# DLRM tower: one-hot table picks moved to a two-term float32r split, simpler pair placement without staging moves, and shallower buffering of the tables and gathered rows

A Trainium2 kernel in raw Bass, reviewed for correctness before it was run.

## The reference

~~~python
import numpy as np
import jax
import jax.numpy as jnp
def _softmax(x, axis=-1):
    return jax.nn.softmax(x, axis=axis)
def _gelu(x):
    return jax.nn.gelu(x, approximate=True)
def _silu(x):
    return jax.nn.silu(x)
def _sigmoid(x):
    return jax.nn.sigmoid(x)
def _layernorm(x, axis=-1, eps=1e-05):
    m = jnp.mean(x, axis=axis, keepdims=True)
    v = jnp.var(x, axis=axis, keepdims=True)
    return (x - m) / jnp.sqrt(v + eps)
def _scatter_add(tgt, idx, src, axis=0):
    return tgt.at[idx].add(src)
def _segment_sum(src, seg, n):
    return jax.ops.segment_sum(src, seg, n)
kernel_name = 'mk_dlrm_tower_d1_rec_r8_636a32'
def setup_inputs(seed: int=0):
    np.random.seed(seed)
    _w = jnp.asarray
    def _rec_inputs():
        import jax
        import jax.numpy as jnp
        _tk = jax.random.key(seed)
        dense_ctx = jax.random.normal(jax.random.fold_in(_tk, 190), (512, 16), jnp.float32)
        ids = jnp.stack([jax.random.randint(jax.random.fold_in(_tk, 200 + f), (512,), 0, v, jnp.int32) for f, v in enumerate([1250, 12500, 125000, 1000, 1000, 1250, 1250, 1000, 1000, 1250, 1250, 12500, 1000, 1000, 12500, 12500, 1000, 1250, 1250, 1000, 1000, 1250, 12500, 1250, 12500, 1250, 1000])], axis=1)
        tbl_0 = 0.05 * jax.random.normal(jax.random.fold_in(_tk, 500 + 0), (1250, 128), jnp.float32)
        tbl_1 = 0.05 * jax.random.normal(jax.random.fold_in(_tk, 500 + 1), (12500, 128), jnp.float32)
        tbl_2 = 0.05 * jax.random.normal(jax.random.fold_in(_tk, 500 + 2), (125000, 128), jnp.float32)
        tbl_3 = 0.05 * jax.random.normal(jax.random.fold_in(_tk, 500 + 3), (1000, 128), jnp.float32)
        tbl_4 = 0.05 * jax.random.normal(jax.random.fold_in(_tk, 500 + 4), (1000, 128), jnp.float32)
        tbl_5 = 0.05 * jax.random.normal(jax.random.fold_in(_tk, 500 + 5), (1250, 128), jnp.float32)
        tbl_6 = 0.05 * jax.random.normal(jax.random.fold_in(_tk, 500 + 6), (1250, 128), jnp.float32)
        tbl_7 = 0.05 * jax.random.normal(jax.random.fold_in(_tk, 500 + 7), (1000, 128), jnp.float32)
        tbl_8 = 0.05 * jax.random.normal(jax.random.fold_in(_tk, 500 + 8), (1000, 128), jnp.float32)
        tbl_9 = 0.05 * jax.random.normal(jax.random.fold_in(_tk, 500 + 9), (1250, 128), jnp.float32)
        tbl_10 = 0.05 * jax.random.normal(jax.random.fold_in(_tk, 500 + 10), (1250, 128), jnp.float32)
        tbl_11 = 0.05 * jax.random.normal(jax.random.fold_in(_tk, 500 + 11), (12500, 128), jnp.float32)
        tbl_12 = 0.05 * jax.random.normal(jax.random.fold_in(_tk, 500 + 12), (1000, 128), jnp.float32)
        tbl_13 = 0.05 * jax.random.normal(jax.random.fold_in(_tk, 500 + 13), (1000, 128), jnp.float32)
        tbl_14 = 0.05 * jax.random.normal(jax.random.fold_in(_tk, 500 + 14), (12500, 128), jnp.float32)
        tbl_15 = 0.05 * jax.random.normal(jax.random.fold_in(_tk, 500 + 15), (12500, 128), jnp.float32)
        tbl_16 = 0.05 * jax.random.normal(jax.random.fold_in(_tk, 500 + 16), (1000, 128), jnp.float32)
        tbl_17 = 0.05 * jax.random.normal(jax.random.fold_in(_tk, 500 + 17), (1250, 128), jnp.float32)
        tbl_18 = 0.05 * jax.random.normal(jax.random.fold_in(_tk, 500 + 18), (1250, 128), jnp.float32)
        tbl_19 = 0.05 * jax.random.normal(jax.random.fold_in(_tk, 500 + 19), (1000, 128), jnp.float32)
        tbl_20 = 0.05 * jax.random.normal(jax.random.fold_in(_tk, 500 + 20), (1000, 128), jnp.float32)
        tbl_21 = 0.05 * jax.random.normal(jax.random.fold_in(_tk, 500 + 21), (1250, 128), jnp.float32)
        tbl_22 = 0.05 * jax.random.normal(jax.random.fold_in(_tk, 500 + 22), (12500, 128), jnp.float32)
        tbl_23 = 0.05 * jax.random.normal(jax.random.fold_in(_tk, 500 + 23), (1250, 128), jnp.float32)
        tbl_24 = 0.05 * jax.random.normal(jax.random.fold_in(_tk, 500 + 24), (12500, 128), jnp.float32)
        tbl_25 = 0.05 * jax.random.normal(jax.random.fold_in(_tk, 500 + 25), (1250, 128), jnp.float32)
        tbl_26 = 0.05 * jax.random.normal(jax.random.fold_in(_tk, 500 + 26), (1000, 128), jnp.float32)
        _rk = jax.random.fold_in(_tk, 7)
        W_top1 = 0.0521996 * jax.random.normal(jax.random.fold_in(_tk, 801), (367, 512), jnp.float32)
        W_top2 = 0.0441942 * jax.random.normal(jax.random.fold_in(_tk, 802), (512, 256), jnp.float32)
        W_top3 = 0.0625 * jax.random.normal(jax.random.fold_in(_tk, 803), (256, 1), jnp.float32)
        b_top1 = jnp.zeros((512,), jnp.float32)
        b_top2 = jnp.zeros((256,), jnp.float32)
        return (dense_ctx, ids, tbl_0, tbl_1, tbl_2, tbl_3, tbl_4, tbl_5, tbl_6, tbl_7, tbl_8, tbl_9, tbl_10, tbl_11, tbl_12, tbl_13, tbl_14, tbl_15, tbl_16, tbl_17, tbl_18, tbl_19, tbl_20, tbl_21, tbl_22, tbl_23, tbl_24, tbl_25, tbl_26, W_top1, b_top1, W_top2, b_top2, W_top3)
    dense_ctx, ids, tbl_0, tbl_1, tbl_2, tbl_3, tbl_4, tbl_5, tbl_6, tbl_7, tbl_8, tbl_9, tbl_10, tbl_11, tbl_12, tbl_13, tbl_14, tbl_15, tbl_16, tbl_17, tbl_18, tbl_19, tbl_20, tbl_21, tbl_22, tbl_23, tbl_24, tbl_25, tbl_26, W_top1, b_top1, W_top2, b_top2, W_top3 = _rec_inputs()
    def _L0_rec_setup():
        import jax, jax.numpy as jnp
        import numpy as np
        NUM_FEATURES = 27
        EMBED_DIM = 128
        BATCH = 4096
        key = jax.random.key(seed)
        inputs = jax.random.normal(key, (BATCH, NUM_FEATURES, EMBED_DIM), dtype=jnp.float32)
        return {'inputs': inputs}
    _L0_rec_all = _L0_rec_setup()
    _L0_rec_in = {k: v for k, v in _L0_rec_all.items() if k in ()}
    del _L0_rec_all
    return {'dense_ctx': dense_ctx, 'ids': ids, 'tbl_0': tbl_0, 'tbl_1': tbl_1, 'tbl_2': tbl_2, 'tbl_3': tbl_3, 'tbl_4': tbl_4, 'tbl_5': tbl_5, 'tbl_6': tbl_6, 'tbl_7': tbl_7, 'tbl_8': tbl_8, 'tbl_9': tbl_9, 'tbl_10': tbl_10, 'tbl_11': tbl_11, 'tbl_12': tbl_12, 'tbl_13': tbl_13, 'tbl_14': tbl_14, 'tbl_15': tbl_15, 'tbl_16': tbl_16, 'tbl_17': tbl_17, 'tbl_18': tbl_18, 'tbl_19': tbl_19, 'tbl_20': tbl_20, 'tbl_21': tbl_21, 'tbl_22': tbl_22, 'tbl_23': tbl_23, 'tbl_24': tbl_24, 'tbl_25': tbl_25, 'tbl_26': tbl_26, 'W_top1': W_top1, 'b_top1': b_top1, 'W_top2': W_top2, 'b_top2': b_top2, 'W_top3': W_top3}
def reference(dense_ctx, ids, tbl_0, tbl_1, tbl_2, tbl_3, tbl_4, tbl_5, tbl_6, tbl_7, tbl_8, tbl_9, tbl_10, tbl_11, tbl_12, tbl_13, tbl_14, tbl_15, tbl_16, tbl_17, tbl_18, tbl_19, tbl_20, tbl_21, tbl_22, tbl_23, tbl_24, tbl_25, tbl_26, W_top1, b_top1, W_top2, b_top2, W_top3):
    import jax
    import jax.numpy as jnp
    def _L0_rec_ref(inputs):
        import jax, jax.numpy as jnp
        import numpy as np
        NUM_FEATURES = 27
        EMBED_DIM = 128
        BATCH = 4096
        interactions = jnp.einsum('bnd,bmd->bnm', inputs, inputs)
        n = inputs.shape[1]
        i, j = jnp.triu_indices(n, k=1)
        return interactions[:, i, j]
    e = jnp.stack([tbl_0[ids[:, 0]], tbl_1[ids[:, 1]], tbl_2[ids[:, 2]], tbl_3[ids[:, 3]], tbl_4[ids[:, 4]], tbl_5[ids[:, 5]], tbl_6[ids[:, 6]], tbl_7[ids[:, 7]], tbl_8[ids[:, 8]], tbl_9[ids[:, 9]], tbl_10[ids[:, 10]], tbl_11[ids[:, 11]], tbl_12[ids[:, 12]], tbl_13[ids[:, 13]], tbl_14[ids[:, 14]], tbl_15[ids[:, 15]], tbl_16[ids[:, 16]], tbl_17[ids[:, 17]], tbl_18[ids[:, 18]], tbl_19[ids[:, 19]], tbl_20[ids[:, 20]], tbl_21[ids[:, 21]], tbl_22[ids[:, 22]], tbl_23[ids[:, 23]], tbl_24[ids[:, 24]], tbl_25[ids[:, 25]], tbl_26[ids[:, 26]]], axis=1)
    z = _L0_rec_ref(e)
    z = z.reshape(z.shape[0], -1)
    h = jnp.concatenate([z, dense_ctx], axis=1)
    h = jnp.maximum(h @ W_top1 + b_top1, 0.0)
    h = jnp.maximum(h @ W_top2 + b_top2, 0.0)
    y = h @ W_top3
    return y
_drawn_inputs = setup_inputs
def setup_inputs(seed=0):
    import zlib
    import numpy as np
    out = dict(_drawn_inputs(seed))
    spreads = {'b_top1': (0.0, 0.1), 'b_top2': (0.0, 0.1)}
    factors = {}
    for name, (base, spread) in spreads.items():
        noise = np.random.default_rng([zlib.crc32(name.encode()), seed]).standard_normal(out[name].shape)
        drawn = base * np.exp(spread * noise) if base else spread * noise
        out[name] = jnp.asarray(drawn.astype(out[name].dtype))
    for name, factor in factors.items():
        out[name] = (out[name] * factor).astype(out[name].dtype)
    return out
~~~

## The kernel before

This version passed the check below.

~~~python
from contextlib import ExitStack
import concourse.bass as bass
from concourse import mybir
F32 = mybir.dt.float32
BF16 = mybir.dt.bfloat16
FP16 = mybir.dt.float16
I32 = mybir.dt.int32
U32 = mybir.dt.uint32
ALU = mybir.AluOpType
ACT = mybir.ActivationFunctionType
P = 128
QUAD = 32
QUADS = P // QUAD
BANK = 512
TGROUP = 4
PICK_ROWS = 8
PICKED = (3, 4, 7, 8, 12, 13, 16, 19)
def pair_place(lower, upper, features):
    half = (features + 1) // 2
    if upper >= half:
        q, row = upper - half, lower
    else:
        q, row = features - upper - half, features - upper + lower
    return q % QUADS, row, q // QUADS
def slot_order(features):
    return list(PICKED) + [t for t in range(features) if t not in PICKED]
def dlrm_tower(nc, ids, ids_picked, row_numbers, dense, picked, gathered, w1, b1, w2, b2, w3, out):
    K = len(picked)
    F = K + len(gathered)
    CHUNKS = ids.shape[1]
    DROWS, B = dense.shape[1:]
    D = gathered[0].shape[1]
    TILES, H1 = w1.shape[1:]
    H2 = w2.shape[2]
    OB1, OB2 = H1 // P, H2 // P
    PR = row_numbers.shape[0]
    BLOCKS = P // QUADS
    REGION = 2 * (BANK // P)
    REGIONS = BLOCKS // REGION
    HALF = (F + 1) // 2
    LOWS = HALF - 1
    assert D == P and B == CHUNKS * P == BANK and F <= QUAD - DROWS and OB1 == 4 and OB2 == 2
    assert F - HALF == LOWS and -(-LOWS // QUADS) == TILES
    GROUPS = [(a, min(a + TGROUP, F)) for a in range(K, F, TGROUP)]
    NG = len(GROUPS)
    with ExitStack() as ctx:
        def sb(name, shape, dt=F32):
            return ctx.enter_context(nc.sbuf_tensor(name, shape, dt))
        def ps(name, shape):
            return ctx.enter_context(nc.psum_tensor(name, shape, F32))
        def sem(name):
            return ctx.enter_context(nc.semaphore(name))
        idx = sb("idx", [P, CHUNKS, F - K], I32)
        rows = sb("rows", [P, CHUNKS, F - K, D])
        embT = sb("embT", [P, CHUNKS, BLOCKS, QUADS, QUAD])
        pairs = sb("pairs", [P, TILES, B])
        staged = sb("staged", [LOWS, 2, LOWS, P])
        ident = sb("ident", [P, P])
        w1_sb = sb("w1_sb", [P, TILES, H1])
        w2_sb = sb("w2_sb", [P, OB1, H2])
        w3_sb = sb("w3_sb", [P, OB2])
        b1_sb = sb("b1_sb", [P, OB1])
        b2_sb = sb("b2_sb", [P, OB2])
        h1 = sb("h1", [P, 2, OB1, P])
        h2 = sb("h2", [P, 2, OB2, P])
        y_sb = sb("y_sb", [1, B])
        rownum = sb("rownum", [PR, PICK_ROWS])
        table = sb("table", [PR, 3, PICK_ROWS, D])
        wanted = sb("wanted", [PR, 3, B], I32)
        wanted16 = sb("wanted16", [PR, 2, B], FP16)
        rest = sb("rest", [PR, 2, PICK_ROWS, D])
        low = sb("low", [PR, 2, PICK_ROWS, D], BF16)
        onehot = sb("onehot", [PR, 2, PICK_ROWS, B], BF16)
        def high_half(t):
            return t.bitcast(BF16).rearrange("p k (d two) -> p k d two", two=2)[:, :, :, 1]
        tp = [ps(f"tp{i}", [P, TGROUP, P]) for i in range(2)]
        gram = [ps(f"gram{i}", [P, REGION, P]) for i in range(2)]
        acc = [ps(f"acc{i}", [P, BANK]) for i in range(2)]
        s_ids = sem("s_ids")
        s_w1 = sem("s_w1")
        s_small = sem("s_small")
        s_dense = sem("s_dense")
        s_moved = sem("s_moved")
        s_y = sem("s_y")
        s_rownum = sem("s_rownum")
        s_table = [sem(f"s_table{i}") for i in range(3)]
        s_wanted = [sem(f"s_wanted{i}") for i in range(3)]
        s_gath = [[sem(f"s_gath{c}_{q}") for q in range(NG)] for c in range(CHUNKS)]
        s_zero = sem("s_zero")
        s_ident = sem("s_ident")
        s_padded = sem("s_padded")
        s_cleared = sem("s_cleared")
        s_wanted16 = sem("s_wanted16")
        s_onehot = sem("s_onehot")
        s_rest = sem("s_rest")
        s_low = sem("s_low")
        s_pick = sem("s_pick")
        s_pickout = sem("s_pickout")
        s_tp = sem("s_tp")
        s_emb = [sem(f"s_emb{i}") for i in range(2)]
        s_gram = sem("s_gram")
        s_pairs = [sem(f"s_pairs_{e}") for e in ("dve", "act")]
        s_h1 = sem("s_h1")
        s_h1out = [sem(f"s_h1out{i}") for i in range(2)]
        s_h2 = sem("s_h2")
        s_h2out = [sem(f"s_h2out{i}") for i in range(2)]
        s_yacc = sem("s_yacc")
        s_yout = sem("s_yout")
        def h1_bank(o):
            return acc[o][:, 0:P] if o < 2 else gram[o - 2][:, 0, :]
        def emb_out(copy, n):
            a, b = GROUPS[n % NG]
            return copy(embT[:, n // NG, :, :, a:b].rearrange("d g s t -> d s g t"),
                        tp[n % 2][:, 0:b - a, :].rearrange("d t (s g) -> d s g t", s=QUADS))
        def pairs_out(copy, c, h, quadrants):
            for s in quadrants:
                at = s * (F - 1) - 1
                b0 = s * BLOCKS + h * REGION
                copy(staged[:, c % 2, :, b0:b0 + REGION],
                     gram[h % 2][QUAD * s:QUAD * s + LOWS, :, at + 1:at + HALF].rearrange("p g u -> p u g"))
                for j in range(QUADS):
                    uppers = range(HALF + j, F, QUADS)
                    src = gram[h % 2][QUAD * s:QUAD * s + F, :, at + uppers[0]:at + uppers[-1] + 1:QUADS]
                    last = copy(pairs[QUAD * j:QUAD * j + F, 0:len(uppers), c * P + b0:c * P + b0 + REGION],
                                src.rearrange("p g r -> p r g"))
            return last
        block = ctx.enter_context(nc.Block())
        @block.sync
        def _(sp):
            def load_picked(i):
                if i >= 3:
                    sp.wait_ge(s_wanted16, i - 2)
                sp.dma_start(wanted[:, i % 3, :],
                             ids_picked[i:i + 1, :].to_broadcast([PR, B])).then_inc(s_wanted[i % 3], 16)
                if i >= 3:
                    sp.wait_ge(s_pick, i - 2)
                rows_of = picked[i].rearrange("(p k) d -> p k d", k=PICK_ROWS)
                cut = PR // 16 * 16
                for a, b in ((0, cut), (cut, PR)):
                    sp.dma_start(table[a:b, i % 3, :, :], rows_of[a:b]).then_inc(s_table[i % 3], 16)
            sp.dma_start(idx[:, :, :], ids).then_inc(s_ids, 16)
            sp.dma_start(rownum[:, :], row_numbers).then_inc(s_rownum, 16)
            for i in range(3):
                load_picked(i)
            sp.dma_start(w2_sb[:, :, :], w2).then_inc(s_small, 16)
            sp.dma_start(w3_sb[:, :], w3).then_inc(s_small, 16)
            sp.dma_start(b1_sb[:, :], b1).then_inc(s_small, 16)
            sp.dma_start(b2_sb[:, :], b2).then_inc(s_small, 16)
            for i in range(3, K):
                load_picked(i)
            sp.dma_start(w1_sb[:, :, :], w1).then_inc(s_w1, 16)
            sp.wait_ge(s_cleared, 1)
            for j in range(QUADS):
                top = QUAD * (j + 1)
                sp.dma_start(pairs[top - DROWS:top, 0, :], dense[j]).then_inc(s_dense, 16)
            def store_y(c):
                sp.wait_ge(s_yout, c + 1)
                sp.dma_start(out[c], y_sb[0:1, c * P:(c + 1) * P]).then_inc(s_y, 16)
            for c in range(CHUNKS):
                for e in range(2):
                    sp.wait_ge(s_pairs[e], REGIONS * (c + 1))
                for upper in range(LOWS, 0, -1):
                    j, row, r = pair_place(0, upper, F)
                    sp.dma_start(pairs[QUAD * j + row:QUAD * j + F, r, c * P:(c + 1) * P],
                                 staged[0:upper, c % 2, upper - 1, :]).then_inc(s_moved, 16)
                if c > 0:
                    store_y(c - 1)
            store_y(CHUNKS - 1)
            sp.wait_ge(s_y, 16 * CHUNKS)
        @block.gpsimd
        def _(pool):
            nc.gpsimd.memset(ident[:, :], 0.0).then_inc(s_zero, 1)
            pool.wait_ge(s_zero, 1)
            nc.gpsimd.affine_select(out=ident[:, :], in_=ident[:, :], compare_op=ALU.not_equal, fill=1.0,
                                    base=0, pattern=[[-1, P]], channel_multiplier=1).then_inc(s_ident, 1)
            pool.wait_ge(s_ids, 16)
            for c in range(CHUNKS):
                for q, (a, b) in enumerate(GROUPS):
                    for t in range(a - K, b - K):
                        pool.indirect_dma_start(
                            rows[:, c, t, :], None, gathered[t],
                            bass.IndirectOffsetOnAxis(ap=idx[:, c, t:t + 1].bitcast(U32), axis=0),
                        ).then_inc(s_gath[c][q], 16)
        @block.tensor
        def _(pe):
            def pick(i):
                pe.wait_ge(s_table[i % 3], 32 * (i // 3 + 1))
                if i >= 2:
                    pe.wait_ge(s_pickout, i - 1)
                for k in range(PICK_ROWS):
                    pe.wait_ge(s_onehot, i * PICK_ROWS + k + 1)
                    nc.tensor.matmul(acc[i % 2][:, :], high_half(table[:, i % 3])[:, k, :],
                                     onehot[:, i % 2, k, :], start=(k == 0), stop=False)
                pe.wait_ge(s_rest, i + 1)
                for k in range(PICK_ROWS):
                    nc.tensor.matmul(acc[i % 2][:, :], high_half(rest[:, i % 2])[:, k, :],
                                     onehot[:, i % 2, k, :], start=False, stop=False)
                pe.wait_ge(s_low, i + 1)
                for k in range(PICK_ROWS):
                    last = nc.tensor.matmul(acc[i % 2][:, :], low[:, i % 2, k, :],
                                            onehot[:, i % 2, k, :], start=False, stop=(k == PICK_ROWS - 1))
                last.then_inc(s_pick, 1)
            def transposes(n):
                c, q = n // NG, n % NG
                a, b = GROUPS[q]
                pe.wait_ge(s_gath[c][q], 16 * (b - a))
                if n >= 2:
                    pe.wait_ge(s_emb[n % 2], n // 2)
                for t in range(a, b):
                    last = nc.tensor.transpose(tp[n % 2][:, t - a, :], rows[:, c, t - K, :], ident[:, :])
                last.then_inc(s_tp, 1)
            def gram_region(c, h):
                n = c * REGIONS + h
                if h < 2 and c > 0:
                    pe.wait_ge(s_h1out[h], 2 * c)
                if n >= 2:
                    for e in range(2):
                        pe.wait_ge(s_pairs[e], n - 1)
                for i in range(REGION):
                    four = embT[:, c, h * REGION + i, :, :]
                    last = nc.tensor.matmul(
                        gram[h % 2][:, i, 0:QUADS * (F - 1)].rearrange("p (s n) -> p s n", s=QUADS),
                        four.rearrange("d s n -> d (s n)"), four[:, :, 1:F], start=True, stop=True)
                last.then_inc(s_gram, 1)
            def layer1(c, o):
                for r in range(TILES):
                    last = nc.tensor.matmul(h1_bank(o), w1_sb[:, r, o * P:(o + 1) * P],
                                            pairs[:, r, c * P:(c + 1) * P], start=(r == 0), stop=(r == TILES - 1))
                last.then_inc(s_h1, 1)
            def layer2(c):
                for o in range(OB2):
                    for i in range(OB1):
                        if i < 2:
                            pe.wait_ge(s_h1out[i], 2 * c + 1)
                        elif o == 0:
                            pe.wait_ge(s_h1out[i % 2], 2 * c + 2)
                        last = nc.tensor.matmul(acc[o][:, 0:P], w2_sb[:, i, o * P:(o + 1) * P],
                                                h1[:, c % 2, i, :], start=(i == 0), stop=(i == OB1 - 1))
                    last.then_inc(s_h2, 1)
            def layer3(c):
                for i in range(OB2):
                    pe.wait_ge(s_h2out[i], c + 1)
                    last = nc.tensor.matmul(acc[0][0:1, 0:P], w3_sb[:, i:i + 1], h2[:, c % 2, i, :],
                                            start=(i == 0), stop=(i == OB2 - 1))
                last.then_inc(s_yacc, 1)
            for i in range(K):
                pick(i)
                if i == 0:
                    pe.wait_ge(s_ident, 1)
                if i < NG:
                    transposes(i)
            pe.wait_ge(s_padded, 1)
            pe.wait_ge(s_pickout, K)
            for c in range(CHUNKS):
                for n in range(NG * c + (OB1 if c > 0 else NG), NG * (c + 1)):
                    transposes(n)
                for bank in range(2):
                    pe.wait_ge(s_emb[bank], (NG * (c + 1) + 1 - bank) // 2)
                for h in range(REGIONS):
                    gram_region(c, h)
                if c > 0:
                    layer2(c - 1)
                    layer3(c - 1)
                if c == 0:
                    pe.wait_ge(s_w1, 16)
                    pe.wait_ge(s_small, 64)
                    pe.wait_ge(s_dense, 16 * QUADS)
                for e in range(2):
                    pe.wait_ge(s_pairs[e], REGIONS * (c + 1))
                pe.wait_ge(s_moved, 16 * LOWS * (c + 1))
                if c > 0:
                    pe.wait_ge(s_yout, c)
                for o in range(OB1):
                    layer1(c, o)
                    if c + 1 < CHUNKS:
                        transposes(NG * (c + 1) + o)
            layer2(CHUNKS - 1)
            layer3(CHUNKS - 1)
        @block.vector
        def _(dve):
            def transposed(n):
                if n % 2 == 0 and n >= NG:
                    dve.wait_ge(s_tp, n + 1)
                    emb_out(nc.vector.tensor_copy, n).then_inc(s_emb[0], 1)
            def h1_block(c, o):
                dve.wait_ge(s_h1, c * OB1 + o + 1)
                nc.vector.tensor_scalar(h1[:, c % 2, o, :], h1_bank(o), b1_sb[:, o:o + 1], 0.0,
                                        ALU.add, ALU.max).then_inc(s_h1out[0], 1)
            def h2_block(c):
                dve.wait_ge(s_h2, c * OB2 + 1)
                nc.vector.tensor_scalar(h2[:, c % 2, 0, :], acc[0][:, 0:P], b2_sb[:, 0:1], 0.0,
                                        ALU.add, ALU.max).then_inc(s_h2out[0], 1)
            def y_row(c):
                dve.wait_ge(s_yacc, c + 1)
                nc.vector.tensor_copy(y_sb[0:1, c * P:(c + 1) * P], acc[0][0:1, 0:P]).then_inc(s_yout, 1)
            dve.wait_ge(s_rownum, 16)
            for i in range(K):
                dve.wait_ge(s_wanted16, i + 1)
                if i >= 2:
                    dve.wait_ge(s_pick, i - 1)
                for k in range(PICK_ROWS):
                    nc.vector.tensor_scalar(onehot[:, i % 2, k, :], wanted16[:, i % 2, :], rownum[:, k:k + 1],
                                            None, ALU.is_equal).then_inc(s_onehot, 1)
                dve.wait_ge(s_table[i % 3], 32 * (i // 3 + 1))
                nc.vector.tensor_tensor(rest[:, i % 2], table[:, i % 3], high_half(table[:, i % 3]),
                                        ALU.subtract).then_inc(s_rest, 1)
                dve.wait_ge(s_rest, i + 1)
                nc.vector.tensor_tensor(low[:, i % 2], rest[:, i % 2], high_half(rest[:, i % 2]),
                                        ALU.subtract).then_inc(s_low, 1)
                if i == 1:
                    nc.vector.memset(pairs[:, :, :], 0.0).then_inc(s_cleared, 1)
                if i == 2:
                    nc.vector.memset(embT[:, :, :, :, F:QUAD].rearrange("d c g s n -> d (c g s) n"),
                                     0.0).then_inc(s_padded, 1)
            dve.wait_ge(s_cleared, 1)
            dve.wait_ge(s_small, 64)
            for c in range(CHUNKS):
                for n in range(NG * c + (OB1 if c > 0 else NG), NG * (c + 1)):
                    transposed(n)
                for h in range(REGIONS):
                    dve.wait_ge(s_gram, c * REGIONS + h + 1)
                    pairs_out(nc.vector.tensor_copy, c, h, (0, 1)).then_inc(s_pairs[0], 1)
                if c > 0:
                    h2_block(c - 1)
                    y_row(c - 1)
                for o in range(OB1):
                    if o % 2 == 0:
                        h1_block(c, o)
                    if c + 1 < CHUNKS:
                        transposed(NG * (c + 1) + o)
            h2_block(CHUNKS - 1)
            y_row(CHUNKS - 1)
        @block.scalar
        def _(act):
            def transposed(n):
                if n % 2 == 1 or n < NG:
                    act.wait_ge(s_tp, n + 1)
                    emb_out(nc.scalar.copy, n).then_inc(s_emb[n % 2], 1)
            def h1_block(c, o):
                act.wait_ge(s_h1, c * OB1 + o + 1)
                nc.scalar.activation(h1[:, c % 2, o, :], h1_bank(o), ACT.Relu,
                                     bias=b1_sb[:, o:o + 1]).then_inc(s_h1out[1], 1)
            def h2_block(c):
                act.wait_ge(s_h2, c * OB2 + 2)
                nc.scalar.activation(h2[:, c % 2, 1, :], acc[1][:, 0:P], ACT.Relu,
                                     bias=b2_sb[:, 1:2]).then_inc(s_h2out[1], 1)
            def convert(i):
                act.wait_ge(s_wanted[i % 3], 16 * (i // 3 + 1))
                if i >= 2:
                    act.wait_ge(s_onehot, (i - 1) * PICK_ROWS)
                nc.scalar.copy(wanted16[:, i % 2, :], wanted[:, i % 3, :]).then_inc(s_wanted16, 1)
            convert(0)
            convert(1)
            for i in range(K):
                if i + 2 < K:
                    convert(i + 2)
                act.wait_ge(s_pick, i + 1)
                nc.scalar.copy(embT[:, :, :, :, i].rearrange("d c g s -> d c s g"),
                               acc[i % 2][:, :].rearrange("d (c s g) -> d c s g", c=CHUNKS, s=QUADS),
                               ).then_inc(s_pickout, 1)
                if i < NG:
                    transposed(i)
            act.wait_ge(s_cleared, 1)
            act.wait_ge(s_small, 64)
            for c in range(CHUNKS):
                for n in range(NG * c + (OB1 if c > 0 else NG), NG * (c + 1)):
                    transposed(n)
                for h in range(REGIONS):
                    act.wait_ge(s_gram, c * REGIONS + h + 1)
                    pairs_out(nc.scalar.copy, c, h, (2, 3)).then_inc(s_pairs[1], 1)
                if c > 0:
                    h2_block(c - 1)
                for o in range(OB1):
                    if o % 2 == 1:
                        h1_block(c, o)
                    if c + 1 < CHUNKS:
                        transposed(NG * (c + 1) + o)
            h2_block(CHUNKS - 1)
def kernel(**inputs):
    import numpy as np
    import concourse.bacc as bacc
    from concourse.bass_utils import run_bass_kernel_spmd
    ids, dense, w1 = inputs["ids"], inputs["dense_ctx"], inputs["W_top1"]
    B, F = ids.shape
    h1 = w1.shape[1]
    drows = dense.shape[1] // QUADS
    order = slot_order(F)
    slot_of = {t: n for n, t in enumerate(order)}
    tiles = pair_place(0, F - 1, F)[2] + 1
    placed = np.zeros((QUADS, QUAD, tiles, h1), w1.dtype)
    pair = 0
    for t in range(F):
        for u in range(t + 1, F):
            lower, upper = sorted((slot_of[t], slot_of[u]))
            placed[pair_place(lower, upper, F)] = w1[pair]
            pair += 1
    placed[:, QUAD - drows:, 0] = w1[pair:].reshape(QUADS, drows, h1)
    K = len(PICKED)
    picked_rows = inputs[f"tbl_{PICKED[0]}"].shape[0]
    laid = {
        "ids": ids[:, order[K:]].reshape(B // P, P, F - K).transpose(1, 0, 2),
        "ids_picked": ids[:, order[:K]].T,
        "row_numbers": np.arange(picked_rows, dtype=np.float32).reshape(-1, PICK_ROWS),
        "dense": dense.T.reshape(QUADS, drows, B),
        "w1": placed.reshape(P, tiles, h1),
        "b1": inputs["b_top1"].reshape(-1, P).T,
        "w2": inputs["W_top2"].reshape(h1 // P, P, -1).transpose(1, 0, 2),
        "b2": inputs["b_top2"].reshape(-1, P).T,
        "w3": inputs["W_top3"].reshape(-1, P).T,
    }
    for t in range(F):
        laid[f"tbl_{t}"] = inputs[f"tbl_{t}"]
    nc = bacc.Bacc("TRN2", target_bir_lowering=False, num_devices=1)
    arrays, ap = {}, {}
    for name, a in laid.items():
        a = np.ascontiguousarray(a)
        arrays[f"in_{name}_dram"] = a
        ap[name] = nc.dram_tensor(f"in_{name}_dram", a.shape, mybir.dt.from_np(a.dtype), kind="ExternalInput").ap()
    out = nc.dram_tensor("out_y_dram", (B // P, 1, P), F32, kind="ExternalOutput").ap()
    tables = [ap[f"tbl_{t}"] for t in order]
    dlrm_tower(nc, ap["ids"], ap["ids_picked"], ap["row_numbers"], ap["dense"], tables[:K], tables[K:],
               ap["w1"], ap["b1"], ap["w2"], ap["b2"], ap["w3"], out)
    r = run_bass_kernel_spmd(nc, [arrays], core_ids=[0])
    return r.results[0]["out_y_dram"].reshape(B, 1)
~~~

## The change

Each of the eight 1000-row tables in `PICKED` is still picked by one-hot matmuls. The fp32 table is now split into two float32r terms, a rounded high part from ScalarE and a residual from VectorE, so 16 matmuls per table replace 24. Pairs are placed by `(upper - 1) % QUADS, lower, (upper - 1) // QUADS`, which lets the PSUM copies write `pairs` directly. That removes `staged` and its SBUF-to-SBUF DMAs, at the price of seven layer-1 tiles instead of four. Tables and ids are double buffered, and `rows` keeps three chunks with the fourth reusing the first slot.

~~~diff
--- before.py
+++ after.py
@@ -1,10 +1,9 @@
 from contextlib import ExitStack
 import concourse.bass as bass
 from concourse import mybir
 F32 = mybir.dt.float32
-BF16 = mybir.dt.bfloat16
-FP16 = mybir.dt.float16
+F32R = mybir.dt.float32r
 I32 = mybir.dt.int32
 U32 = mybir.dt.uint32
 ALU = mybir.AluOpType
 ACT = mybir.ActivationFunctionType
@@ -13,16 +12,12 @@
 QUADS = P // QUAD
 BANK = 512
 TGROUP = 4
 PICK_ROWS = 8
+ROWBUFS = 3
 PICKED = (3, 4, 7, 8, 12, 13, 16, 19)
-def pair_place(lower, upper, features):
-    half = (features + 1) // 2
-    if upper >= half:
-        q, row = upper - half, lower
-    else:
-        q, row = features - upper - half, features - upper + lower
-    return q % QUADS, row, q // QUADS
+def pair_place(lower, upper):
+    return (upper - 1) % QUADS, lower, (upper - 1) // QUADS
 def slot_order(features):
     return list(PICKED) + [t for t in range(features) if t not in PICKED]
 def dlrm_tower(nc, ids, ids_picked, row_numbers, dense, picked, gathered, w1, b1, w2, b2, w3, out):
     K = len(picked)
@@ -36,12 +31,10 @@
     PR = row_numbers.shape[0]
     BLOCKS = P // QUADS
     REGION = 2 * (BANK // P)
     REGIONS = BLOCKS // REGION
-    HALF = (F + 1) // 2
-    LOWS = HALF - 1
     assert D == P and B == CHUNKS * P == BANK and F <= QUAD - DROWS and OB1 == 4 and OB2 == 2
-    assert F - HALF == LOWS and -(-LOWS // QUADS) == TILES
+    assert TILES == pair_place(0, F - 1)[2] + 1 and CHUNKS == ROWBUFS + 1
     GROUPS = [(a, min(a + TGROUP, F)) for a in range(K, F, TGROUP)]
     NG = len(GROUPS)
     with ExitStack() as ctx:
         def sb(name, shape, dt=F32):
@@ -50,12 +43,11 @@
             return ctx.enter_context(nc.psum_tensor(name, shape, F32))
         def sem(name):
             return ctx.enter_context(nc.semaphore(name))
         idx = sb("idx", [P, CHUNKS, F - K], I32)
-        rows = sb("rows", [P, CHUNKS, F - K, D])
+        rows = sb("rows", [P, ROWBUFS, F - K, D])
         embT = sb("embT", [P, CHUNKS, BLOCKS, QUADS, QUAD])
         pairs = sb("pairs", [P, TILES, B])
-        staged = sb("staged", [LOWS, 2, LOWS, P])
         ident = sb("ident", [P, P])
         w1_sb = sb("w1_sb", [P, TILES, H1])
         w2_sb = sb("w2_sb", [P, OB1, H2])
         w3_sb = sb("w3_sb", [P, OB2])
@@ -64,36 +56,31 @@
         h1 = sb("h1", [P, 2, OB1, P])
         h2 = sb("h2", [P, 2, OB2, P])
         y_sb = sb("y_sb", [1, B])
         rownum = sb("rownum", [PR, PICK_ROWS])
-        table = sb("table", [PR, 3, PICK_ROWS, D])
-        wanted = sb("wanted", [PR, 3, B], I32)
-        wanted16 = sb("wanted16", [PR, 2, B], FP16)
-        rest = sb("rest", [PR, 2, PICK_ROWS, D])
-        low = sb("low", [PR, 2, PICK_ROWS, D], BF16)
-        onehot = sb("onehot", [PR, 2, PICK_ROWS, B], BF16)
-        def high_half(t):
-            return t.bitcast(BF16).rearrange("p k (d two) -> p k d two", two=2)[:, :, :, 1]
+        wanted = sb("wanted", [PR, 2, B], I32)
+        table = sb("table", [PR, 2, PICK_ROWS, D])
+        high = sb("high", [PR, 2, PICK_ROWS, D], F32R)
+        low = sb("low", [PR, 2, PICK_ROWS, D], F32R)
+        onehot = sb("onehot", [PR, 2, PICK_ROWS, B], F32R)
         tp = [ps(f"tp{i}", [P, TGROUP, P]) for i in range(2)]
         gram = [ps(f"gram{i}", [P, REGION, P]) for i in range(2)]
         acc = [ps(f"acc{i}", [P, BANK]) for i in range(2)]
         s_ids = sem("s_ids")
         s_w1 = sem("s_w1")
         s_small = sem("s_small")
         s_dense = sem("s_dense")
-        s_moved = sem("s_moved")
         s_y = sem("s_y")
         s_rownum = sem("s_rownum")
-        s_table = [sem(f"s_table{i}") for i in range(3)]
-        s_wanted = [sem(f"s_wanted{i}") for i in range(3)]
+        s_table = [sem(f"s_table{i}") for i in range(2)]
+        s_wanted = [sem(f"s_wanted{i}") for i in range(2)]
         s_gath = [[sem(f"s_gath{c}_{q}") for q in range(NG)] for c in range(CHUNKS)]
         s_zero = sem("s_zero")
         s_ident = sem("s_ident")
         s_padded = sem("s_padded")
         s_cleared = sem("s_cleared")
-        s_wanted16 = sem("s_wanted16")
         s_onehot = sem("s_onehot")
-        s_rest = sem("s_rest")
+        s_high = sem("s_high")
         s_low = sem("s_low")
         s_pick = sem("s_pick")
         s_pickout = sem("s_pickout")
         s_tp = sem("s_tp")
@@ -113,60 +100,47 @@
             return copy(embT[:, n // NG, :, :, a:b].rearrange("d g s t -> d s g t"),
                         tp[n % 2][:, 0:b - a, :].rearrange("d t (s g) -> d s g t", s=QUADS))
         def pairs_out(copy, c, h, quadrants):
             for s in quadrants:
-                at = s * (F - 1) - 1
-                b0 = s * BLOCKS + h * REGION
-                copy(staged[:, c % 2, :, b0:b0 + REGION],
-                     gram[h % 2][QUAD * s:QUAD * s + LOWS, :, at + 1:at + HALF].rearrange("p g u -> p u g"))
+                b0 = c * P + s * BLOCKS + h * REGION
                 for j in range(QUADS):
-                    uppers = range(HALF + j, F, QUADS)
-                    src = gram[h % 2][QUAD * s:QUAD * s + F, :, at + uppers[0]:at + uppers[-1] + 1:QUADS]
-                    last = copy(pairs[QUAD * j:QUAD * j + F, 0:len(uppers), c * P + b0:c * P + b0 + REGION],
+                    uppers = range(1 + j, F, QUADS)
+                    at = s * (F - 1) + j
+                    src = gram[h % 2][QUAD * s:QUAD * s + F, :, at:at + QUADS * (len(uppers) - 1) + 1:QUADS]
+                    last = copy(pairs[QUAD * j:QUAD * j + F, 0:len(uppers), b0:b0 + REGION],
                                 src.rearrange("p g r -> p r g"))
             return last
         block = ctx.enter_context(nc.Block())
         @block.sync
         def _(sp):
             def load_picked(i):
-                if i >= 3:
-                    sp.wait_ge(s_wanted16, i - 2)
-                sp.dma_start(wanted[:, i % 3, :],
-                             ids_picked[i:i + 1, :].to_broadcast([PR, B])).then_inc(s_wanted[i % 3], 16)
-                if i >= 3:
-                    sp.wait_ge(s_pick, i - 2)
+                if i >= 2:
+                    sp.wait_ge(s_onehot, (i - 1) * PICK_ROWS)
+                sp.dma_start(wanted[:, i % 2, :],
+                             ids_picked[i:i + 1, :].to_broadcast([PR, B])).then_inc(s_wanted[i % 2], 16)
+                if i >= 2:
+                    sp.wait_ge(s_low, i - 1)
                 rows_of = picked[i].rearrange("(p k) d -> p k d", k=PICK_ROWS)
                 cut = PR // 16 * 16
                 for a, b in ((0, cut), (cut, PR)):
-                    sp.dma_start(table[a:b, i % 3, :, :], rows_of[a:b]).then_inc(s_table[i % 3], 16)
+                    sp.dma_start(table[a:b, i % 2, :, :], rows_of[a:b]).then_inc(s_table[i % 2], 16)
             sp.dma_start(idx[:, :, :], ids).then_inc(s_ids, 16)
-            sp.dma_start(rownum[:, :], row_numbers).then_inc(s_rownum, 16)
-            for i in range(3):
-                load_picked(i)
+            load_picked(0)
+            load_picked(1)
             sp.dma_start(w2_sb[:, :, :], w2).then_inc(s_small, 16)
             sp.dma_start(w3_sb[:, :], w3).then_inc(s_small, 16)
             sp.dma_start(b1_sb[:, :], b1).then_inc(s_small, 16)
             sp.dma_start(b2_sb[:, :], b2).then_inc(s_small, 16)
-            for i in range(3, K):
+            for i in range(2, K):
                 load_picked(i)
             sp.dma_start(w1_sb[:, :, :], w1).then_inc(s_w1, 16)
             sp.wait_ge(s_cleared, 1)
             for j in range(QUADS):
                 top = QUAD * (j + 1)
                 sp.dma_start(pairs[top - DROWS:top, 0, :], dense[j]).then_inc(s_dense, 16)
-            def store_y(c):
+            for c in range(CHUNKS):
                 sp.wait_ge(s_yout, c + 1)
                 sp.dma_start(out[c], y_sb[0:1, c * P:(c + 1) * P]).then_inc(s_y, 16)
-            for c in range(CHUNKS):
-                for e in range(2):
-                    sp.wait_ge(s_pairs[e], REGIONS * (c + 1))
-                for upper in range(LOWS, 0, -1):
-                    j, row, r = pair_place(0, upper, F)
-                    sp.dma_start(pairs[QUAD * j + row:QUAD * j + F, r, c * P:(c + 1) * P],
-                                 staged[0:upper, c % 2, upper - 1, :]).then_inc(s_moved, 16)
-                if c > 0:
-                    store_y(c - 1)
-            store_y(CHUNKS - 1)
             sp.wait_ge(s_y, 16 * CHUNKS)
         @block.gpsimd
         def _(pool):
             nc.gpsimd.memset(ident[:, :], 0.0).then_inc(s_zero, 1)
@@ -174,41 +148,39 @@
             nc.gpsimd.affine_select(out=ident[:, :], in_=ident[:, :], compare_op=ALU.not_equal, fill=1.0,
                                     base=0, pattern=[[-1, P]], channel_multiplier=1).then_inc(s_ident, 1)
             pool.wait_ge(s_ids, 16)
             for c in range(CHUNKS):
+                if c == ROWBUFS:
+                    pool.wait_ge(s_tp, NG)
                 for q, (a, b) in enumerate(GROUPS):
                     for t in range(a - K, b - K):
                         pool.indirect_dma_start(
-                            rows[:, c, t, :], None, gathered[t],
+                            rows[:, c % ROWBUFS, t, :], None, gathered[t],
                             bass.IndirectOffsetOnAxis(ap=idx[:, c, t:t + 1].bitcast(U32), axis=0),
                         ).then_inc(s_gath[c][q], 16)
         @block.tensor
         def _(pe):
             def pick(i):
-                pe.wait_ge(s_table[i % 3], 32 * (i // 3 + 1))
+                pe.wait_ge(s_high, i + 1)
                 if i >= 2:
                     pe.wait_ge(s_pickout, i - 1)
                 for k in range(PICK_ROWS):
                     pe.wait_ge(s_onehot, i * PICK_ROWS + k + 1)
-                    nc.tensor.matmul(acc[i % 2][:, :], high_half(table[:, i % 3])[:, k, :],
-                                     onehot[:, i % 2, k, :], start=(k == 0), stop=False)
-                pe.wait_ge(s_rest, i + 1)
-                for k in range(PICK_ROWS):
-                    nc.tensor.matmul(acc[i % 2][:, :], high_half(rest[:, i % 2])[:, k, :],
-                                     onehot[:, i % 2, k, :], start=False, stop=False)
+                    nc.tensor.matmul(acc[i % 2][:, :], high[:, i % 2, k, :], onehot[:, i % 2, k, :],
+                                     start=(k == 0), stop=False)
                 pe.wait_ge(s_low, i + 1)
                 for k in range(PICK_ROWS):
-                    last = nc.tensor.matmul(acc[i % 2][:, :], low[:, i % 2, k, :],
-                                            onehot[:, i % 2, k, :], start=False, stop=(k == PICK_ROWS - 1))
+                    last = nc.tensor.matmul(acc[i % 2][:, :], low[:, i % 2, k, :], onehot[:, i % 2, k, :],
+                                            start=False, stop=(k == PICK_ROWS - 1))
                 last.then_inc(s_pick, 1)
             def transposes(n):
                 c, q = n // NG, n % NG
                 a, b = GROUPS[q]
                 pe.wait_ge(s_gath[c][q], 16 * (b - a))
                 if n >= 2:
                     pe.wait_ge(s_emb[n % 2], n // 2)
                 for t in range(a, b):
-                    last = nc.tensor.transpose(tp[n % 2][:, t - a, :], rows[:, c, t - K, :], ident[:, :])
+                    last = nc.tensor.transpose(tp[n % 2][:, t - a, :], rows[:, c % ROWBUFS, t - K, :], ident[:, :])
                 last.then_inc(s_tp, 1)
             def gram_region(c, h):
                 n = c * REGIONS + h
                 if h < 2 and c > 0:
@@ -266,9 +238,8 @@
                     pe.wait_ge(s_small, 64)
                     pe.wait_ge(s_dense, 16 * QUADS)
                 for e in range(2):
                     pe.wait_ge(s_pairs[e], REGIONS * (c + 1))
-                pe.wait_ge(s_moved, 16 * LOWS * (c + 1))
                 if c > 0:
                     pe.wait_ge(s_yout, c)
                 for o in range(OB1):
                     layer1(c, o)
@@ -294,19 +265,16 @@
                 dve.wait_ge(s_yacc, c + 1)
                 nc.vector.tensor_copy(y_sb[0:1, c * P:(c + 1) * P], acc[0][0:1, 0:P]).then_inc(s_yout, 1)
             dve.wait_ge(s_rownum, 16)
             for i in range(K):
-                dve.wait_ge(s_wanted16, i + 1)
+                dve.wait_ge(s_wanted[i % 2], 16 * (i // 2 + 1))
                 if i >= 2:
                     dve.wait_ge(s_pick, i - 1)
                 for k in range(PICK_ROWS):
-                    nc.vector.tensor_scalar(onehot[:, i % 2, k, :], wanted16[:, i % 2, :], rownum[:, k:k + 1],
+                    nc.vector.tensor_scalar(onehot[:, i % 2, k, :], wanted[:, i % 2, :], rownum[:, k:k + 1],
                                             None, ALU.is_equal).then_inc(s_onehot, 1)
-                dve.wait_ge(s_table[i % 3], 32 * (i // 3 + 1))
-                nc.vector.tensor_tensor(rest[:, i % 2], table[:, i % 3], high_half(table[:, i % 3]),
-                                        ALU.subtract).then_inc(s_rest, 1)
-                dve.wait_ge(s_rest, i + 1)
-                nc.vector.tensor_tensor(low[:, i % 2], rest[:, i % 2], high_half(rest[:, i % 2]),
+                dve.wait_ge(s_high, i + 1)
+                nc.vector.tensor_tensor(low[:, i % 2], table[:, i % 2], high[:, i % 2].bitcast(F32),
                                         ALU.subtract).then_inc(s_low, 1)
                 if i == 1:
                     nc.vector.memset(pairs[:, :, :], 0.0).then_inc(s_cleared, 1)
                 if i == 2:
@@ -343,22 +311,23 @@
             def h2_block(c):
                 act.wait_ge(s_h2, c * OB2 + 2)
                 nc.scalar.activation(h2[:, c % 2, 1, :], acc[1][:, 0:P], ACT.Relu,
                                      bias=b2_sb[:, 1:2]).then_inc(s_h2out[1], 1)
-            def convert(i):
-                act.wait_ge(s_wanted[i % 3], 16 * (i // 3 + 1))
-                if i >= 2:
-                    act.wait_ge(s_onehot, (i - 1) * PICK_ROWS)
-                nc.scalar.copy(wanted16[:, i % 2, :], wanted[:, i % 3, :]).then_inc(s_wanted16, 1)
-            convert(0)
-            convert(1)
+            def split(i):
+                act.wait_ge(s_table[i % 2], 32 * (i // 2 + 1))
+                if i >= 2:
+                    act.wait_ge(s_pick, i - 1)
+                nc.scalar.copy(high[:, i % 2], table[:, i % 2]).then_inc(s_high, 1)
+            act.dma_start(rownum[:, :], row_numbers).then_inc(s_rownum, 16)
+            split(0)
+            split(1)
             for i in range(K):
-                if i + 2 < K:
-                    convert(i + 2)
                 act.wait_ge(s_pick, i + 1)
                 nc.scalar.copy(embT[:, :, :, :, i].rearrange("d c g s -> d c s g"),
                                acc[i % 2][:, :].rearrange("d (c s g) -> d c s g", c=CHUNKS, s=QUADS),
                                ).then_inc(s_pickout, 1)
+                if i + 2 < K:
+                    split(i + 2)
                 if i < NG:
                     transposed(i)
             act.wait_ge(s_cleared, 1)
             act.wait_ge(s_small, 64)
@@ -385,15 +354,15 @@
     h1 = w1.shape[1]
     drows = dense.shape[1] // QUADS
     order = slot_order(F)
     slot_of = {t: n for n, t in enumerate(order)}
-    tiles = pair_place(0, F - 1, F)[2] + 1
+    tiles = pair_place(0, F - 1)[2] + 1
     placed = np.zeros((QUADS, QUAD, tiles, h1), w1.dtype)
     pair = 0
     for t in range(F):
         for u in range(t + 1, F):
             lower, upper = sorted((slot_of[t], slot_of[u]))
-            placed[pair_place(lower, upper, F)] = w1[pair]
+            placed[pair_place(lower, upper)] = w1[pair]
             pair += 1
     placed[:, QUAD - drows:, 0] = w1[pair:].reshape(QUADS, drows, h1)
     K = len(PICKED)
     picked_rows = inputs[f"tbl_{PICKED[0]}"].shape[0]
~~~

## The check

The check is the build for the chip, then a run in the instruction-level simulator with its race detector on. The run must end, and the outputs must be finite and agree with the reference within bounds. The ways it can end:

A. it passes
B. a data race: two accesses to the same memory (SBUF, PSUM or DRAM) that nothing orders, a PSUM bank conflict among them
C. a semaphore race: a wait that different increments can meet, or an increment or clear that is not ordered with a wait and can change what the wait sees
D. deadlock or hang: instructions wait on each other for ever, whether the build finds the cycle, the simulator stops, or the run times out
E. NaN or inf turns up in an output or on the way
F. wrong values: finite, but they differ from the reference by more than the check allows
G. a read of memory that was never written or still holds another tile's data, or an access out of bounds
H. the build refuses the kernel: no space, an operand or instruction that the hardware rules do not allow, or a check of the builder such as low-precision accumulation
I. the chip stops the program with an error

## The review, before the run

**Operand rules for float32r (highest risk).** `high`, `low` and `onehot` are allocated as `F32R`. Each is written only by an instruction whose output is that dtype: `nc.scalar.copy(high...)`, the subtract into `low`, and `tensor_scalar(... ALU.is_equal)`. No DMA or memset feeds a float32r matmul operand, and both operands of each pick matmul are `F32R`. The shapes are K=125, M=128, N=512, with contiguous rows and one fp32 bank of output. K=125 is odd, and no rule seen here forbids that. `wanted` is int32 compared with an fp32 pointer scalar; the values stay below 1000, so the comparison is exact.

**SBUF space.** The large terms in bytes per partition:
- `embT` 65536, `onehot` 32768, `rows` 3·19·128·4 = 29184
- `pairs` 14336, `w1_sb` 14336
- `table`, `high` and `low` 8192 each
- `w2_sb`, `h1` and `wanted` 4096 each; `h2` and `y_sb` 2048 each

With the small tensors the total is about 198000. The Trainium skill's SBUF page leaves about 208 KiB (212992) usable on trn2, so this fits. It would not fit in 192 KiB. PSUM is unchanged at 2+4+2 = 8 banks.

**`table` and `s_table`.** SP refills slot i%2 after `sp.wait_ge(s_low, i - 1)`, so the subtract for i-2 is done. That subtract waited on `s_high`, so the ScalarE copy is done too. The two DMAs give 32 per load, against `32 * (i // 2 + 1)`. Increments of load i+2 cannot meet the wait for load i, because the chain runs through `s_high` and `s_low`. VectorE no longer waits on `s_table`, but `s_high` carries that order.

**`wanted`.** The refill waits for `s_onehot` ≥ (i-1)·8, which means all eight compares of i-2 are done. The wait `16 * (i // 2 + 1)` matches one DMA per use.

**`high`, `low`, `onehot`.** `split(i)` and the VectorE trip both wait for `s_pick` ≥ i-1. `pick` waits for `s_low` before its last eight matmuls, so `s_pick` also proves that VectorE finished reading `high`.

**Deadlock.** `split(i+2)` follows the pick copy of i. It needs load i+2, which needs the one-hots and `low` of i, and `s_pick` already implies both. `pick(i+2)` then finds `s_high`. `transposed(i)` comes after the split and needs only `transposes(i)`, which PE issues directly after `pick(i)`. No cycle appears.

**`rows` reuse.** The fourth chunk writes slot 0 after `pool.wait_ge(s_tp, NG)`. The first five increments are exactly chunk 0's five groups, its only readers. Each chunk has its own `s_gath`, so no counts mix.

**Pair layout.** Gram column s·26+upper-1 equals `at + 4r` for upper = 1+j+4r. The lengths are 7, 7, 6, 6. The largest column read is 78+1+24 = 103, inside the 104 written. The destination (quadrant j, row lower, tile r) equals `pair_place`. TILES = 25//4+1 = 7, which meets the assert.

**Unused pair cells.** Rows with lower ≥ upper hold finite gram values against zero weights in `placed`. Row 27 and the unwritten parts of tile 6 are cleared by the memset. Dense rows 28–31 do not overlap the copies of rows 0–26.

**Removed `s_moved`.** Its DMAs are gone. `pairs` now has only the memset, the dense loads and the PSUM copies as writers. `layer1` waits on `s_cleared`'s successors `s_dense` and `s_pairs`. Column ranges per chunk are never reused.

**Output and `rownum`.** SP stores after `s_yout`. VectorE waits on `s_rownum`, whose load is now issued from ScalarE's queue.

**PSUM banks.** The `acc`, `gram` and `tp` hand-offs keep their waits. Each pick group starts once and finishes before its bank is read.

**Numerics.** The residual is taken against the rounded `high`, so high plus low recovers nearly full fp32. One-hot products are exact, and accumulation is in fp32.

The place that deserves the least trust is the float32r path at build time, with the larger SBUF total second.

A 80%, B 3%, C 2%, D 2%, E 1%, F 3%, G 1%, H 7%, I 1%.
Forecast: A.

## The result

The version passed the check.

## Why

It passes because each shallower buffer received a wait on its new last reader, and the new pair layout is the same formula on the host and in the PSUM copies.

**`table`.** PE read `table` before; now only ScalarE's split and VectorE's subtract do. SP refills a slot after `sp.wait_ge(s_low, i - 1)`. The subtract for load i-2 is increment i-1 of `s_low`, and it had itself waited on `dve.wait_ge(s_high, i + 1)` for its own trip. So one wait covers both readers. Each load adds 32, matching `32 * (i // 2 + 1)`, and the next load into that slot cannot start before that wait is met. Refilling on `s_high` would have let the DMA overwrite rows the subtract still reads, a data race (not run).

**`high`, `low`, `onehot`.** `split(i)` and VectorE's trip i both wait for `s_pick` to reach i-1, so `pick(i-2)` has ended. `pick` waits on `s_low` before its last eight matmuls, so the same wait shows that VectorE has finished reading `high`. On ScalarE the wait inside `split` repeats one already met: `split(i + 2)` follows `act.wait_ge(s_pick, i + 1)`, which is the same count.

**`wanted`.** The refill waits for `(i - 1) * PICK_ROWS`, which is every compare of loads 0 to i-2.

**`rows`.** PE's first five transpose groups are `transposes(0)` to `transposes(4)`, one after each of the first five picks. They are chunk 0's groups and the only readers of slot 0 then, so `pool.wait_ge(s_tp, NG)` with NG = 5 frees the slot. With `NG - 1`, nothing would order the last group's transposes against the gathers into it (not run).

**Progress.** ScalarE runs `split(i + 2)` before `transposed(i)`. That split needs load i+2, hence the one-hots and `low` of trip i. Both were already needed for `s_pick`, which ScalarE has just waited on, so no cycle closes.

**Pair layout.** Gram column upper-1 for upper = 1+j+4r is j+4r, so `at = s * (F - 1) + j` with step four is right. The run lengths are 7, 7, 6 and 6, and the largest column is 78+1+24 = 103 of the 104 written. An `at` one too large would pair wrong values and, at that maximum, reach column 104, which `gram_region` does not write (not run). Cells with lower ≥ upper hold finite gram values against zeros in `placed`. Row 27 of each quadrant, rows 28 to 31 of tiles 1 to 6, and quadrants 2 and 3 of tile 6 stay zero from the memset. With `staged` and its moves gone, dropping the `s_moved` wait removes no order that is still needed.

**Build.** The tensors come to 198,000 bytes per partition, below the limit the review quotes. The float32r operands are written by engine instructions. The Trainium skill's page "DMA: Bandwidth & Descriptors" says a float32r destination always casts and that casting DMAs go through GpSimd only, so loading `high` directly from SP would have broken that rule (not run).

**Numerics.** `low` is the table minus the stored `high`, read through `.bitcast(F32)`, so what the copy rounds away goes into the second term, which is itself stored as float32r.

**Not settled.** The pass shows the error is inside the bounds but not by how much. Nothing shown gives float32r's mantissa width or says whether `low` is needed; no run leaves it out.

## On a chip

The pass leaves open whether the chip rounds float32r on the ScalarE copy and in the matmul as the simulator does, and so how large the pick error is there. This rests on nothing shown: the code takes the residual against the stored `high`, but no chip run and no statement of the format's bits is given.

## The review in hindsight

The review was right. The deciding step was following each reused slot to its new last reader, above all "`s_pick` also proves that VectorE finished reading `high`" and the refill of `table` after `s_low`. The byte count of about 198000 and the largest gram column of 103 closed the space and bounds questions with numbers.

One part was thinner than the rest. "The residual is taken against the rounded `high`, so high plus low recovers nearly full fp32. One-hot products are exact" assumes how float32r rounds and multiplies without a source. The code supports the first half only as far as the stored value goes: the residual is taken against what `high` holds, but `low` is stored as float32r too, and neither that rounding nor what PE does with the terms is visible there. Likewise "no rule seen here forbids that" for K=125 argues from absence. The pass bears out the forecast but not those statements in detail. Putting the main doubt on the float32r build path and the larger SBUF total was sensible.

## What to carry to other kernels

When a buffer loses a slot or gains a new reader, name its last reader on each engine again and check that the refill is ordered after all of them, with the count worked out for the reused slot. When a staging move is deleted, check that the remaining copies still fill every cell the consumer reads, or that a memset does; a zero weight covers a cell only if the cell holds a written, finite value. For a split into a rounded term and a residual, see that the residual is taken against the stored rounded value, and that every float32r tile is filled by an instruction allowed to cast.
